# A change to a kernel

A Trainium2 kernel in Tile for eight cores. Each change is traced through the code before it is run; then its result is given, and at the end why.

## The inputs

From the reference program:

~~~python
kernel_name = 'mk_seq_postln_d1_jaxref_r8_d86d16'
_drawn_inputs = setup_float32
def setup_float32(seed: int=0):
    np.random.seed(seed)
    _w = jnp.asarray
    def _L0_attn_setup():
        import jax, jax.numpy as jnp
        import numpy as np
        B, S, D_IN, D_H = (8, 512, 128, 128)
        def _uniform(k, shape, bound):
            return jax.random.uniform(k, shape, jnp.float32, -bound, bound)
        def log_g(v):
            return jnp.where(v >= 0, jnp.log(jnp.where(v >= 0, v + 0.5, 1.0)), -jax.nn.softplus(-v))
        key = jax.random.key(0)
        ks = jax.random.split(key, 5)
        stdv = 1.0 / np.sqrt(D_IN)
        x = jax.random.normal(ks[0], (B, S, D_IN), jnp.float32)
        Wz = _uniform(ks[1], (D_H, D_IN), stdv)
        bz = _uniform(ks[2], (D_H,), stdv)
        Wh = _uniform(ks[3], (D_H, D_IN), stdv)
        bh = _uniform(ks[4], (D_H,), stdv)
        return {'x': x, 'Wz': Wz, 'bz': bz, 'Wh': Wh, 'bh': bh}
    _L0_attn_in = _L0_attn_setup()
    def _L0_ffn_setup():
        import jax, jax.numpy as jnp
        import numpy as np
        B, T, E, C, H, G = (2, 256, 8, 128, 256, 16)
        key = jax.random.key(0)
        ks = jax.random.split(key, 7)
        return {'hidden_states': jax.random.normal(ks[0], (B, T, C), jnp.float32), 'w_red': jax.random.normal(ks[1], (C, G), jnp.float32) * 0.02, 'wg': jax.random.normal(ks[2], (E, G), jnp.float32), 'W1': jax.random.normal(ks[3], (E, C, H), jnp.float32) * 0.02, 'b1': jax.random.normal(ks[4], (E, H), jnp.float32) * 0.02, 'W2': jax.random.normal(ks[5], (E, H, C), jnp.float32) * 0.02, 'b2': jax.random.normal(ks[6], (E, C), jnp.float32) * 0.02}
    _L0_ffn_in = _L0_ffn_setup()
    _d = {'L0_attn_x': _L0_attn_in['x'], 'L0_attn_Wz': _L0_attn_in['Wz'], 'L0_attn_bz': _L0_attn_in['bz'], 'L0_attn_Wh': _L0_attn_in['Wh'], 'L0_attn_bh': _L0_attn_in['bh'], 'L0_ffn_w_red': _L0_ffn_in['w_red'], 'L0_ffn_wg': _L0_ffn_in['wg'], 'L0_ffn_W1': _L0_ffn_in['W1'], 'L0_ffn_b1': _L0_ffn_in['b1'], 'L0_ffn_W2': _L0_ffn_in['W2'], 'L0_ffn_b2': _L0_ffn_in['b2']}
    _x0 = _d['L0_attn_x']
    _d['L0_attn_x'] = jax.random.normal(jax.random.fold_in(jax.random.key(0), 1), (8, 512, 128), dtype=_x0.dtype)
    del _x0
    return _d
def setup_float32(seed=0):
    import zlib
    import numpy as np
    out = dict(_drawn_inputs(seed))
    spreads = {}
    factors = {'L0_attn_bz': 8.0,
     'L0_ffn_w_red': 8.0,
     'L0_ffn_wg': 8.0,
     'L0_ffn_W1': 8.0,
     'L0_ffn_b1': 8.0,
     'L0_ffn_W2': 8.0,
     'L0_ffn_b2': 8.0}
    for name, (base, spread) in spreads.items():
        noise = np.random.default_rng([zlib.crc32(name.encode()), seed]).standard_normal(out[name].shape)
        drawn = base * np.exp(spread * noise) if base else spread * noise
        out[name] = jnp.asarray(drawn.astype(out[name].dtype))
    for name, factor in factors.items():
        out[name] = (out[name] * factor).astype(out[name].dtype)
    return out
def setup_inputs():
    return {k: jnp.asarray(v).astype(jnp.bfloat16) for k, v in setup_float32(0).items()}
~~~

## The kernel

This version passes the check below. Lines that stand in the diff are not repeated here, as marked.

~~~python
# ... lines 1 to 4 stand in the diff
ALU = mybir.AluOpType
ACTF = mybir.ActivationFunctionType
AX = mybir.AxisListType
EPS = 1e-5
BIG = 1e30
def input_shard_spec():
    return {"L0_attn_x": (("core_a", "core_b", "hbm"), None, None)}
def kernel(tc, ins, outs):
    nc = tc.nc
    V, A, G, P = nc.vector, nc.scalar, nc.gpsimd, nc.tensor
    x = ins["L0_attn_x"]
    Wz, bz, Wh, bh = (ins["L0_attn_" + k] for k in ("Wz", "bz", "Wh", "bh"))
    w_red, wg, W1, b1, W2, b2 = (
        ins["L0_ffn_" + k] for k in ("w_red", "wg", "W1", "b1", "W2", "b2")
    )
    out = outs[0]
    with (
        tc.sbuf_pool(name="sb", bufs=1) as sb,
        tc.psum_pool(name="ps", bufs=1) as ps,
        tc.manual_schedule(),
    ):
        dums = {}
# ... lines 27 to 34 stand in the diff
        wgs = sb.tile([8, 16], BF16, name="wgs")
        w1 = sb.tile([128, 8, 128, 2], BF16, name="w1")
# ... lines 37 to 48 stand in the diff
            return t
        def diag(src, fill, name):
            t = sb.tile([128, 128], BF16, name=name)
            G.affine_select(out=t[:], in_=src[:], compare_op=ALU.is_equal, fill=fill, base=0,
                            pattern=[[-1, 128]], channel_multiplier=1)
# ... lines 54 to 60 stand in the diff
        G.dma_start(out=bias[:, 1:2], in_=bh[:].rearrange("(p o) -> p o", o=1))
        mhalf = const(G, [128, 2], F32, -0.5, "mhalf")
        identf = sb.tile([8, 8], F32, name="identf")
        V.tensor_copy(identf[:], ident[0:8, 0:8])
# ... lines 65 to 71 stand in the diff
        for o in (0, 4):
            G.affine_select(out=nb[:], in_=nb[:], compare_op=ALU.not_equal, fill=0.0, base=-o,
                            pattern=[[-1, 4]], channel_multiplier=1)
        b2a = const(V, [128, 2, 128], BF16, 0.0, "b2a")
# ... lines 76 to 81 stand in the diff
        load(b2a[32:40], b2[:, None, :].to_broadcast([8, 2, 128]))
        load(
# ... lines 84 to 98 stand in the diff
            if tag not in dums:
                ndum[0] += 1
                pd = bank(tag, [128, 512], F32, f"pd{ndum[0]}")
                dums[tag] = pd
# ... lines 103 to 356 stand in the diff
            G.iota(iota40[:, o : o + 8], pattern=[[1, 8]], base=0, channel_multiplier=0,
# ... lines 358 to 422 stand in the diff
~~~

## The check

Each version is built for the chip and then run in the instruction-level simulator with its race detector on. The run must end, and the outputs must be finite and agree with the reference within bounds. A version can fail by a data race, a semaphore race, a deadlock, NaN or inf, wrong values, a read of memory that it has not written, or a refusal by the build. The simulator fills memory that was never written with NaN and refuses most reads of bytes that still belong to an earlier tile. Tile gives a tile its slot at its first write; tiles of one tag take their slots in the order in which the code first writes them, while other ready work may be reordered; a deadlock over slots is found when the kernel is built.

## Change 1, to the kernel above

~~~diff
--- before.py
+++ after.py
@@ -1,4 +1,9 @@
 from concourse import mybir
+from concourse.libnrt import (
+    PhysicalAddress,
+    get_dma_mask_from_physical,
+    logical_to_physical_core_id,
+)
 F32 = mybir.dt.float32
 BF16 = mybir.dt.bfloat16
 U32 = mybir.dt.uint32
@@ -27,8 +32,7 @@
         def bank(tag, shape, dt, name):
             dums.pop(tag, None)
             return ps.tile(shape, dt, name=name, tag=tag, bufs=1)
-        xin = sb.tile([128, 2, 2, 128], BF16, name="xin")
-        xr = x[0, :, :].rearrange("(h p j) c -> h p j c", h=2, j=2)
+        xin = sb.tile([128, 4, 128], BF16, name="xin")
         wzh = sb.tile([128, 2, 128], BF16, name="wzh")
         bias = sb.tile([128, 2], BF16, name="bias")
         wred = sb.tile([128, 16], BF16, name="wred")
@@ -37,12 +41,12 @@
         w2 = sb.tile([128, 8, 2, 128], BF16, name="w2")
         def load(o, i):
             nc.sync.dma_start(out=o, in_=i)
-        load(xin[:, 0], xr[0])
+        load(xin[:, 0], x[0, 0:128, :])
         load(wzh[:, 1], Wh[:, :])
         load(wzh[:, 0], Wz[:, :])
+        load(xin[:, 1:4], x[0, 128:512, :].rearrange("(t p) c -> p t c", p=128))
+        load(bias[:, 0:1], bz[:].rearrange("(p o) -> p o", o=1))
         load(wred[:], w_red[:, :])
-        load(bias[:, 0:1], bz[:].rearrange("(p o) -> p o", o=1))
-        load(xin[:, 1], xr[1])
         def const(eng, shape, dt, val, name):
             t = sb.tile(shape, dt, name=name)
             eng.memset(t[:], val)
@@ -54,7 +58,7 @@
             return t
         warm = const(V, [128, 1], F32, 0.0, "warm")
         dz = const(V, [128, 512], BF16, 0.0, "dz")
-        A.activation(warm[:], warm[:], ACTF.Sigmoid)
+        A.activation(warm[:], warm[:], ACTF.Gelu)
         one = const(G, [128, 128], BF16, 1.0, "one")
         ident = diag(one, 0.0, "ident")
         G.dma_start(out=wgs[:], in_=wg[:, :])
@@ -65,7 +69,8 @@
         cb = sb.tile([128, 128], BF16, name="cb")
         V.tensor_scalar(cb[:], ident[:], -1.0 / 128, None, ALU.add)
         cf = sb.tile([128, 136], F32, name="cf")
-        V.tensor_copy(cf[:, 0:128], cb[:])
+        V.tensor_scalar(cf[:, 0:128], cb[:], 0.25, None, ALU.mult)
+        wrx = sb.tile([128, 8], F32, name="wrx")
         big = const(V, [8, 16], F32, 1e4, "big")
         b1a = const(V, [128, 4, 128, 2], BF16, 0.0, "b1a")
         nb = const(G, [8, 4], F32, -BIG, "nb")
@@ -76,6 +81,7 @@
         four = const(V, [128, 128], BF16, 4.0, "four")
         onehot = const(V, [128, 4, 128], BF16, 0.0, "onehot")
         epsb = const(V, [128, 1], F32, (EPS / 128.0) ** 0.5, "epsb")
+        half = const(V, [128, 1], F32, 0.5, "half")
         iota40 = sb.tile([128, 40], F32, name="iota40")
         load(w1[:].rearrange("c e q k -> c e (q k)"), W1[:, :, :].rearrange("e c h -> c e h"))
         load(b1a[32:40].rearrange("e p q k -> e p (q k)"), b1[:, None, :].to_broadcast([8, 4, 256]))
@@ -84,15 +90,18 @@
             w2[:].rearrange("q e k c -> q e (k c)"),
             W2[:, :, :].rearrange("e (q k) c -> q e (k c)", k=2),
         )
-        xT = sb.tile([128, 2, 128, 2], BF16, name="xT")
-        xTf = sb.tile([128, 2, 128, 2], F32, name="xTf")
-        H = sb.tile([128, 2, 128, 2], F32, name="H")
-        bsc = sb.tile([128, 4], F32, name="bsc")
+        xT = sb.tile([128, 512], BF16, name="xT")
+        xTf = sb.tile([128, 512], F32, name="xTf")
+        H = sb.tile([128, 512], F32, name="H")
+        CH = (slice(0, 128), slice(128, 384), slice(384, 512))
+        def ts(t):
+            return slice(128 * t, 128 * t + 128)
+        bsc = sb.tile([128, 3], F32, name="bsc")
         wT = sb.tile([128, 2, 128], BF16, name="wT")
-        gate = [{}, {}]
+        gate = [{}, {}, {}]
         ndum = [0]
         def copy(eng, o, i):
-            (A.copy if eng is A else V.tensor_copy)(o, i)
+            (A.copy if eng is A else eng.tensor_copy)(o, i)
         def dummy(tag, n, cols=128):
             if n == 0:
                 return
@@ -103,254 +112,211 @@
             pd = dums[tag]
             for _ in range(n):
                 P.matmul(pd[:, 0:cols], lhsT=dz[:, 0:128], rhs=dz[:, 0:cols], start=True, stop=True)
-        def xpose(h):
-            px = bank(f"b{h}", [128, 2, 128], BF16, f"px{h}")
-            for j in range(2):
-                P.transpose(px[:, j], xin[:, h, j], ident[:])
-            copy((V, A)[h], xT[:, h], px[:].rearrange("d j p -> d p j"))
-        def proj(h, which=((1, "p"), (0, "z"))):
-            rhs = xT[:, h].rearrange("d p j -> d (p j)")
-            for i, name in which:
-                tag = ("c0", "c1", "b2", "b3")[2 * h + 1 - i]
-                kp = bank(tag, [128, 256], F32, f"kp{h}{name}")
-                gate[h][name] = kp
-                P.matmul(kp[:], lhsT=wT[:, i], rhs=rhs, start=True, stop=True)
-        def gates_act(h):
-            kp, kz = gate[h]["p"], gate[h]["z"]
-            for n in ("sg", "zs", "a", "g", "b"):
-                gate[h][n] = sb.tile([128, 256], F32, name=f"{n}{h}")
-            A.activation(gate[h]["sg"][:], kp[:], ACTF.Sigmoid, bias=bsc[:, 1:2])
-            A.activation(gate[h]["zs"][:], kz[:], ACTF.Sigmoid, bias=bsc[:, 0:1])
-            A.activation(gate[h]["a"][:], kz[:], ACTF.Sigmoid, bias=bsc[:, 2:3], scale=-1.0)
-        def gates_dve(h, i):
-            g = gate[h]
-            if i == 0:
-                V.scalar_tensor_tensor(g["g"][:], g["p"][:], bsc[:, 3:4], g["sg"][:], ALU.add, ALU.max)
+        def xpose(lo, hi, tag):
+            px = bank(tag, [128, hi - lo, 128], BF16, f"px{lo}")
+            for t in range(lo, hi):
+                P.transpose(px[:, t - lo], xin[:, t], ident[:])
+            return px
+        def proj(c, i, name, dst):
+            gate[c][name] = dst
+            P.matmul(dst, lhsT=wT[:, i], rhs=xT[:, CH[c]], start=True, stop=True)
+        def gt(c, n):
+            if n not in gate[c]:
+                w = CH[c].stop - CH[c].start
+                gate[c][n] = sb.tile([128, w], F32, name=f"{n}{c}")[:]
+            return gate[c][n]
+        def g_th(c):
+            A.activation(gt(c, "th"), gate[c]["p"], ACTF.Tanh, bias=bsc[:, 1:2], scale=0.25)
+        def g_tz(c):
+            A.activation(gt(c, "tz"), gate[c]["z"], ACTF.Tanh, bias=bsc[:, 0:1], scale=0.5)
+        def g_a(c):
+            A.activation(gt(c, "a"), gate[c]["tz"], ACTF.Identity, bias=half[:], scale=-0.5)
+        def g_u(c):
+            V.scalar_tensor_tensor(gt(c, "u"), gate[c]["p"], bsc[:, 2:3], gate[c]["th"], ALU.add, ALU.max)
+        def g_tp(c, eng):
+            eng.tensor_scalar(gt(c, "tp"), gate[c]["tz"], 1.0, None, ALU.add)
+        def g_b(c):
+            V.scalar_tensor_tensor(gt(c, "b"), gate[c]["u"], 1.0, gate[c]["tp"], ALU.add, ALU.mult)
+        def scan(c):
+            o = CH[c].start
+            V.tensor_tensor_scan(
+                H[:, CH[c]], gate[c]["a"], gate[c]["b"], H[:, o - 1 : o] if o else 2.0, ALU.mult, ALU.add
+            )
+        land = nc.dram_tensor("land", [8, 512, 128], BF16)
+        S = {}
+        def buf(name, shape, dt=F32):
+            return sb.tile(shape, dt, name=name)
+        lga = buf("lga", [128, 4, 8])
+        mxa = buf("mxa", [128, 4, 8])
+        ixa = buf("ixa", [128, 4, 8], U32)
+        ssqa = buf("ssqa", [128, 4])
+        rstda = buf("rstda", [128, 4])
+        wa = buf("wa", [128, 4, 2])
+        junk = buf("junk", [128, 2, 128])
+        x1a = buf("x1a", [128, 4, 128], BF16)
+        Da = buf("Da", [128, 4, 2, 128], BF16)
+        oha = buf("oha", [128, 512], BF16)
+        xma = [buf(f"xm{c}", [128, 2, CH[c].stop - CH[c].start], BF16) for c in range(3)]
+        gha = [buf(f"gh{c}", [128, 8, CH[c].stop - CH[c].start], BF16) for c in range(3)]
+        za = buf("za", [128, 4, 128])
+        sta = buf("sta", [128, 4, 6])
+        mva = buf("mva", [128, 4, 2])
+        r2a = buf("r2a", [128, 4])
+        ota = [buf(f"ot{t}", [128, 128], BF16) for t in range(4)]
+        def chunk(t):
+            c = (0, 1, 1, 2)[t]
+            o = 128 * t - CH[c].start
+            return c, slice(o, o + 128)
+        def yc(t, tag):
+            S["psy", t] = bank(tag, [128, 136], F32, f"psy{t}")
+            P.matmul(S["psy", t][:, 0:128], lhsT=xT[:, ts(t)], rhs=cb[:], start=True, stop=False)
+        def yr(t):
+            P.matmul(S["psy", t][:, 128:136], lhsT=xTf[:, ts(t)], rhs=wrx[:], start=False, stop=False)
+        def yh(t):
+            P.matmul(S["psy", t][:], lhsT=H[:, ts(t)], rhs=cf[:], start=False, stop=True)
+        def logits(t):
+            V.tensor_copy(lga[:, t], S["psy", t][:, 128:136])
+        def square(t):
+            A.activation(junk[:, t % 2], S["psy", t][:, 0:128], ACTF.Square, scale=128.0 ** -0.5,
+                         bias=epsb[:], accum_out=ssqa[:, t : t + 1])
+        def rstd(lo, hi):
+            G.tensor_tensor(rstda[:, lo:hi], ssqa[:, lo:hi], mhalf[:, 0 : hi - lo], ALU.pow)
+        def argmax(tt):
+            for t in tt:
+                V.max(mxa[:, t], lga[:, t])
+            for t in tt:
+                V.max_index(ixa[:, t], mxa[:, t], lga[:, t])
+        def mask(t, s, eng):
+            if s == 0:
+                eng.tensor_scalar(Da[:, t, 0], ident4[:], ixa[:, t, 0:1], None, ALU.is_gt)
             else:
-                V.tensor_tensor(g["b"][:], g["g"][:], g["zs"][:], ALU.mult)
-        def scan(h):
-            init = 0.5 if h == 0 else H[:, 0, 127, 1:2]
-            V.tensor_tensor_scan(
-                H[:, h].rearrange("d p j -> d (p j)"), gate[h]["a"][:], gate[h]["b"][:],
-                init, ALU.mult, ALU.add,
-            )
-        every = [sb.tile([128, 8, 256], BF16, name=f"every{h}") for h in range(2)]
-        ots = [sb.tile([128, 256], BF16, name=f"ot{h}") for h in range(2)]
-        S = [{}, {}]
-        def T(h, name, shape, dt=F32):
-            t = sb.tile(shape, dt, name=f"{name}_{h}")
-            S[h][name] = t
-            return t
-        def yc(h, j):
-            if h == 0:
-                S[h]["psy", j] = bank(("b0", "c2")[j], [128, 136], F32, f"psy0{j}")[:]
+                eng.tensor_scalar(Da[:, t, 1], identb[:], ixa[:, t, 0:1], None, ALU.is_le)
+        def hot(t, eng):
+            eng.tensor_scalar(onehot[:, t, 0:40], iota40[:], ixa[:, t, 0:1], None, ALU.is_equal)
+        def ohT(lo, hi, tag, eng):
+            pso = bank(tag, [128, hi - lo, 128], F32, f"pso{lo}")
+            for t in range(lo, hi):
+                P.matmul(pso[:, t - lo], lhsT=onehot[:, t], rhs=ident[:], start=True, stop=True)
+            copy(eng, oha[:, 128 * lo : 128 * hi], pso[:].rearrange("e j t -> e (j t)"))
+        def x1mul(t, eng):
+            o, i, r = x1a[:, t], S["psy", t][:, 0:128], rstda[:, t : t + 1]
+            if eng is A:
+                A.activation(o, i, ACTF.Copy, scale=r)
             else:
-                if j == 0:
-                    S[h]["t"] = bank("b1", [128, 2, 136], F32, "psy1")
-                S[h]["psy", j] = S[h]["t"][:, j]
-            P.matmul(S[h]["psy", j][:, 0:128], lhsT=xT[:, h, :, j], rhs=cb[:], start=True, stop=False)
-        def yr(h, j):
-            P.matmul(S[h]["psy", j][:, 128:136], lhsT=xTf[:, h, :, j], rhs=cf[:, 128:136],
-                     start=False, stop=False)
-        def yh(h, j):
-            P.matmul(S[h]["psy", j], lhsT=H[:, h, :, j], rhs=cf[:], start=False, stop=True)
-        def logits(h):
-            lg = T(h, "lg", [128, 2, 8])
-            for j in range(2):
-                V.tensor_copy(lg[:, j], S[h]["psy", j][:, 128:136])
-        def squares(h):
-            psy = [S[h]["psy", j] for j in range(2)]
-            ssq = T(h, "ssq", [128, 2])
-            junk = T(h, "junk", [128, 2, 128])
-            rstd = T(h, "rstd", [128, 2])
-            if h == 0:
-                for j in range(2):
-                    A.activation(junk[:, j], psy[j][:, 0:128], ACTF.Square, scale=128.0 ** -0.5,
-                                 bias=epsb[:], accum_out=ssq[:, j : j + 1])
-                    G.tensor_tensor(rstd[:, j : j + 1], ssq[:, j : j + 1], mhalf[:, 0:1], ALU.pow)
-            else:
-                bst = T(h, "bst", [128, 2, 6])
-                bmv = T(h, "bmv", [128, 2, 2])
-                for j in range(2):
-                    V.bn_stats(bst[:, j], psy[j][:, 0:128])
-                for j in range(2):
-                    V.bn_aggr(bmv[:, j], bst[:, j])
-                V.tensor_scalar(ssq[:], bmv[:, :, 1], EPS, None, ALU.add)
-                G.tensor_tensor(rstd[:], ssq[:], mhalf[:], ALU.pow)
-        def argmax(h):
-            lg = S[h]["lg"]
-            mx = T(h, "mx", [128, 2, 8])
-            ix = T(h, "ix", [128, 2, 8], U32)
-            for j in range(2):
-                V.max(mx[:, j], lg[:, j])
-            for j in range(2):
-                V.max_index(ix[:, j], mx[:, j], lg[:, j])
-        def masks(h):
-            ix = S[h]["ix"]
-            D = T(h, "D", [128, 2, 2, 128], BF16)
-            for j in range(2):
-                V.tensor_scalar(D[:, j, 0], ident4[:], ix[:, j, 0:1], None, ALU.is_gt)
-                V.tensor_scalar(D[:, j, 1], identb[:], ix[:, j, 0:1], None, ALU.is_le)
-        def hot(h, eng):
-            ix = S[h]["ix"]
-            for j in range(2):
-                eng.tensor_scalar(onehot[:, 2 * h + j, 0:40], iota40[:], ix[:, j, 0:1], None, ALU.is_equal)
-        def ohT(h, eng):
-            pso = bank(("c3", "b2")[h], [128, 2, 128], F32, f"pso{h}")
-            oh = T(h, "oh", [128, 256], BF16)
-            for j in range(2):
-                P.matmul(pso[:, j], lhsT=onehot[:, 2 * h + j], rhs=ident[:], start=True, stop=True)
-            copy(eng, oh[:], pso[:].rearrange("e j t -> e (j t)"))
-        def x1mul(h):
-            psy, rstd = [S[h]["psy", j] for j in range(2)], S[h]["rstd"]
-            x1 = T(h, "x1", [128, 2, 128], BF16)
-            for j in range(2):
-                if h == 0:
-                    A.activation(x1[:, j], psy[j][:, 0:128], ACTF.Copy, scale=rstd[:, j : j + 1])
-                else:
-                    V.tensor_scalar(x1[:, j], psy[j][:, 0:128], rstd[:, j : j + 1], None, ALU.mult)
-        def xmask_pe(h, j):
-            x1, D = S[h]["x1"], S[h]["D"]
-            if j == 0:
-                T(h, "xm", [128, 2, 256], BF16)
-                if h == 0:
-                    S[h]["px"] = [bank(t, [128, 2, 128], F32, f"psx{t}")[:] for t in ("b2", "b3")]
-                else:
-                    t = bank("b3", [128, 2, 2, 128], F32, "psx1")
-                    S[h]["px"] = [t[:, 0], t[:, 1]]
-            P.matmul(S[h]["px"][j], lhsT=x1[:, j], rhs=D[:, j].rearrange("t s u -> t (s u)"),
+                V.tensor_scalar(o, i, r, None, ALU.mult)
+        def xmask_pe(t, tag):
+            S["px", t] = bank(tag, [128, 2, 128], F32, f"psx{t}")
+            P.matmul(S["px", t][:], lhsT=x1a[:, t], rhs=Da[:, t].rearrange("t s u -> t (s u)"),
                      start=True, stop=True)
-        def xmask_out(h, j, eng):
-            copy(eng, S[h]["xm"][:, :, j * 128 : (j + 1) * 128], S[h]["px"][j])
-        def score_a(h):
-            lg, rstd, mx = (S[h][k] for k in ("lg", "rstd", "mx"))
-            nh = T(h, "nh", [128, 2])
-            bi = T(h, "bi", [128, 2])
-            th = T(h, "th", [128, 2, 8])
-            G.tensor_scalar(nh[:], rstd[:], -0.5, None, ALU.mult)
-            G.tensor_tensor(bi[:], mx[:, :, 0], nh[:], ALU.mult)
-            G.tensor_scalar(bi[:], bi[:], -1.0, None, ALU.mult)
-            for j in range(2):
-                A.activation(th[:, j], lg[:, j], ACTF.Tanh,
-                             bias=bi[:, j : j + 1], scale=nh[:, j : j + 1])
-        def score_b(h):
-            th, ix = S[h]["th"], S[h]["ix"]
-            sr = T(h, "sr", [128, 2])
-            m = T(h, "m", [128, 2, 2])
-            w = T(h, "w", [128, 2, 2])
-            V.tensor_scalar(th[:], th[:], 1.0, None, ALU.add)
-            V.tensor_scalar(m[:, :, 0], ix[:, :, 0], 4.0, None, ALU.is_lt)
-            V.reciprocal(th[:], th[:])
-            V.tensor_scalar(m[:, :, 1], ix[:, :, 0], 4.0, None, ALU.is_ge)
-            V.tensor_reduce(sr[:], th[:], AX.X, ALU.add)
-            V.tensor_scalar(sr[:], sr[:], 2.0, -8.0, ALU.mult, ALU.add)
-            V.reciprocal(sr[:], sr[:])
-            V.tensor_tensor(w[:], m[:], sr[:, :, None].to_broadcast([128, 2, 2]), ALU.mult)
-        def l1(h, p):
-            oh, xm = S[h]["oh"], S[h]["xm"]
-            gh = S[h].get("gh") or T(h, "gh", [128, 8, 256], BF16)
-            p1 = bank(f"c{p}", [128, 2, 256], F32, f"p1_{h}{p}")
+        def xmask_out(t, eng):
+            c, sl = chunk(t)
+            copy(eng, xma[c][:, :, sl], S["px", t][:])
+        th = buf("th", [128, 4, 8])
+        sr = buf("sr", [128, 4])
+        msel = buf("msel", [128, 4, 2])
+        def score_a(lo, hi):
+            n, r = hi - lo, slice(lo, hi)
+            G.tensor_tensor(th[:, r], mxa[:, r, 0:1].to_broadcast([128, n, 8]), lga[:, r], ALU.subtract)
+            G.tensor_tensor(th[:, r], th[:, r], rstda[:, r, None].to_broadcast([128, n, 8]), ALU.mult)
+            A.activation(th[:, r], th[:, r], ACTF.Tanh, scale=0.5)
+        def score_b(lo, hi):
+            n, r = hi - lo, slice(lo, hi)
+            V.tensor_scalar(th[:, r], th[:, r], 1.0, None, ALU.add)
+            V.tensor_scalar(msel[:, r, 0], ixa[:, r, 0], 4.0, None, ALU.is_lt)
+            V.reciprocal(th[:, r], th[:, r])
+            V.tensor_scalar(msel[:, r, 1], ixa[:, r, 0], 4.0, None, ALU.is_ge)
+            V.tensor_reduce(sr[:, r], th[:, r], AX.X, ALU.add)
+            V.tensor_scalar(sr[:, r], sr[:, r], 2.0, -8.0, ALU.mult, ALU.add)
+            V.reciprocal(sr[:, r], sr[:, r])
+            V.tensor_tensor(wa[:, r], msel[:, r], sr[:, r, None].to_broadcast([128, n, 2]), ALU.mult)
+        def l1(c, p):
+            xm, n = xma[c], CH[c].stop - CH[c].start
+            p1 = bank(f"c{p}", [128, 2, n], F32, f"p1_{c}{p}")
             for k in range(2):
                 P.matmul(p1[:, k], lhsT=w1[:, p, :, k], rhs=xm[:, 0], start=True, stop=False)
                 P.matmul(p1[:, k], lhsT=w1[:, 4 + p, :, k], rhs=xm[:, 1], start=False, stop=False)
-                P.matmul(p1[:, k], lhsT=b1a[:, p, :, k], rhs=oh[:], start=False, stop=True)
-            A.activation(gh[:, 2 * p : 2 * p + 2], p1[:], ACTF.Gelu)
-        def l2(h, j, lo, hi):
-            oh, gh = S[h]["oh"], S[h]["gh"]
-            js = slice(j * 128, (j + 1) * 128)
+                P.matmul(p1[:, k], lhsT=b1a[:, p, :, k], rhs=oha[:, CH[c]], start=False, stop=True)
+            A.activation(gha[c][:, 2 * p : 2 * p + 2], p1[:], ACTF.Gelu)
+        def l2(t, tag, lo=0, hi=8):
+            c, sl = chunk(t)
             if lo == 0:
-                p2 = bank(f"b{h + 2 * j}", [128, 2, 128], F32, f"p2_{h}{j}")
-                S[h]["p2", j] = p2
-                P.matmul(p2[:], lhsT=oh[:, js], rhs=b2a[:], start=True, stop=False)
-            p2 = S[h]["p2", j]
+                S["p2", t] = bank(tag, [128, 2, 128], F32, f"p2_{t}")
+                P.matmul(S["p2", t][:], lhsT=oha[:, ts(t)], rhs=b2a[:], start=True, stop=False)
             for i in range(lo, hi):
                 p, k = i // 2, i % 2
-                P.matmul(p2[:], lhsT=gh[:, i, js], rhs=w2[:, p::4, k, :], start=False, stop=(i == 7))
-        def ln2_z(h, j, s):
-            w, x1 = S[h]["w"], S[h]["x1"]
-            z, p2 = S[h].get("z") or T(h, "z", [128, 2, 128]), S[h]["p2", j]
-            V.scalar_tensor_tensor(z[:, j], p2[:, s], w[:, j, s : s + 1], z[:, j] if s else x1[:, j],
+                P.matmul(S["p2", t][:], lhsT=gha[c][:, i, sl], rhs=w2[:, p::4, k, :], start=False,
+                         stop=(i == 7))
+        def l2s(t, s, tag):
+            c, sl = chunk(t)
+            ps_ = bank(tag, [128, 128], F32, f"p2_{t}{s}")
+            S["p2", t, s] = ps_
+            P.matmul(ps_[:], lhsT=oha[:, ts(t)], rhs=b2a[:, s], start=True, stop=False)
+            for i in range(8):
+                p, k = i // 2, i % 2
+                P.matmul(ps_[:], lhsT=gha[c][:, i, sl], rhs=w2[:, p + 4 * s, k, :], start=False,
+                         stop=(i == 7))
+        def ln2_z(t, s):
+            p2 = S["p2", t, s][:] if ("p2", t, s) in S else S["p2", t][:, s]
+            V.scalar_tensor_tensor(za[:, t], p2, wa[:, t, s : s + 1], za[:, t] if s else x1a[:, t],
                                    ALU.mult, ALU.add)
-        def ln2_st(h, j):
-            st = S[h].get("st") or T(h, "st", [128, 2, 6])
-            V.bn_stats(st[:, j], S[h]["z"][:, j])
-        def ln2_ag(h, j):
-            mv = S[h].get("mv") or T(h, "mv", [128, 2, 2])
-            V.bn_aggr(mv[:, j], S[h]["st"][:, j])
-        def ln2_r(h, j):
-            r2 = S[h].get("r2") or T(h, "r2", [128, 2])
-            V.tensor_scalar(r2[:, j : j + 1], S[h]["mv"][:, j, 1:2], EPS, None, ALU.add)
-            G.tensor_tensor(r2[:, j : j + 1], r2[:, j : j + 1], mhalf[:, 0:1], ALU.pow)
-        def ln2(h):
-            ln2_z(h, 0, 0)
-            ln2_z(h, 0, 1)
-            ln2_st(h, 0)
-            ln2_ag(h, 0)
-            ln2_r(h, 0)
-            ln2_z(h, 1, 0)
-            ln2_z(h, 1, 1)
-            ln2_st(h, 1)
-            ln2_ag(h, 1)
-            ln2_r(h, 1)
-            norm2(h, 0)
-            norm2(h, 1)
-        def norm2(h, j):
-            z, mv, r2 = (S[h][k] for k in ("z", "mv", "r2"))
-            V.tensor_scalar(ots[h][:, j * 128 : (j + 1) * 128], z[:, j], mv[:, j, 0:1],
-                            r2[:, j : j + 1], ALU.subtract, ALU.mult)
-        def wtrans(i, tag, eng):
+        def ln2_st(t):
+            V.bn_stats(sta[:, t], za[:, t])
+            V.bn_aggr(mva[:, t], sta[:, t])
+            V.tensor_scalar(r2a[:, t : t + 1], mva[:, t, 1:2], EPS, None, ALU.add)
+            G.tensor_tensor(r2a[:, t : t + 1], r2a[:, t : t + 1], mhalf[:, 0:1], ALU.pow)
+        def norm2(t):
+            V.tensor_scalar(ota[t][:], za[:, t], mva[:, t, 0:1], r2a[:, t : t + 1],
+                            ALU.subtract, ALU.mult)
+        def route(arm, src, dst):
+            base = arm.logical - arm.logical % 8
+            a, b = (logical_to_physical_core_id(base + r) for r in (src, dst))
+            return PhysicalAddress.from_phys(b), get_dma_mask_from_physical(a, b)
+        def send(cc, t):
+            for arm in tc.SwitchCoreId([mybir.EngineType.Pool, mybir.EngineType.SP], n=128):
+                rank = arm.logical % 8
+                if rank:
+                    pa, mask = route(arm, rank, 0)
+                    cc.remote_dma(land[rank, ts(t), :], ota[t][:], remote_sem=cc.sems[t],
+                                  local_sem=cc.sems[4 + t], pid=pa.pnc, routing_id=pa.rid,
+                                  dma_engine_mask=mask)
+                    if t == 3:
+                        for q in range(4):
+                            cc.wait_inc(cc.sems[4 + q], mask.bit_count(), acquire_for_writing=[ota[q][:]],
+                                        block_collective=True)
+                else:
+                    if t == 0:
+                        cc.wait_entry_barrier(synchronizes=[land[:]])
+                    total = sum(route(arm, r, 0)[1].bit_count() for r in range(1, 8))
+                    cc.wait_inc(cc.sems[t], total, acquire=[land[:, ts(t), :]])
+                    nc.sync.dma_start(
+                        out=out[1:8, ts(t), :].rearrange("r (a t) c -> r a (t c)", t=8),
+                        in_=land[1:8, ts(t), :].rearrange("r (a t) c -> r a (t c)", t=8),
+                    )
+        def own(t):
+            A.dma_start(out=out[0, ts(t), :], in_=ota[t][:])
+        def wtrans(i, tag):
             pw = bank(tag, [128, 128], BF16, f"pw{i}")
             P.transpose(pw[:], wzh[:, i], ident[:])
-            copy(eng, wT[:, i], pw[:])
+            if i:
+                A.activation(wT[:, 1], pw[:], ACTF.Copy, scale=2.0)
+            else:
+                V.tensor_copy(wT[:, 0], pw[:])
+        wsq = buf("wgsq", [8, 16])
+        wss = buf("wgssq", [8, 1])
+        wgn = buf("wgn", [8, 16])
+        wrT = buf("wrT", [16, 128])
+        wgT = buf("wgT", [16, 8])
         dummy("c0", 3, 512)
         dummy("c0", 2)
-        xpose(0)
+        px = xpose(0, 1, "b0")
+        V.tensor_copy(xT[:, 0:128], px[:, 0])
         dummy("c0", 2)
-        wtrans(1, "b2", A)
+        wtrans(1, "b2")
         dummy("c0", 3)
-        wtrans(0, "b3", V)
-        proj(0, ((1, "p"),))
-        sq = sb.tile([8, 16], F32, name="wgsq")
-        ssq = sb.tile([8, 1], F32, name="wgssq")
-        wgn = sb.tile([8, 16], F32, name="wgn")
-        wrT = sb.tile([16, 128], F32, name="wrT")
-        wgT = sb.tile([16, 8], F32, name="wgT")
-        A.activation(sq[:], wgs[:], ACTF.Square, accum_out=ssq[:])
-        G.tensor_tensor(ssq[:], ssq[:], mhalf[0:8, 0:1], ALU.pow)
-        G.tensor_copy(xTf[:, 0], xT[:, 0])
-        G.tensor_copy(b1a[0:8].rearrange("e p q k -> e p (q k)"), nb[:, :, None].to_broadcast([8, 4, 256]))
-        V.tensor_copy(bsc[:, 1:2], bias[:, 1:2])
-        V.tensor_scalar(bsc[:, 3:4], bias[:, 1:2], 0.5, None, ALU.add)
-        pr = bank("c3", [16, 128], F32, "pr")
-        P.matmul(pr[:], lhsT=wred[:], rhs=cb[:], start=True, stop=True)
-        proj(0, ((0, "z"),))
-        V.tensor_copy(bsc[:, 0:1], bias[:, 0:1])
-        V.tensor_scalar(bsc[:, 2:3], bias[:, 0:1], -1.0, None, ALU.mult)
-        gates_act(0)
-        V.tensor_copy(wrT[:], pr[:])
-        V.scalar_tensor_tensor(wgn[:], big[:], ssq[:, 0:1], wgs[:], ALU.min, ALU.mult)
-        yc(0, 0)
-        yc(0, 1)
-        pg = bank("b2", [16, 8], F32, "pg")
-        P.transpose(pg[:], wgn[:], identf[:])
-        gates_dve(0, 0)
-        V.tensor_copy(wgT[:], pg[:])
-        xpose(1)
-        pwr = bank("c3", [128, 8], F32, "pwr")
-        dummy("b3", 2)
-        P.matmul(pwr[:], lhsT=wrT[:], rhs=wgT[:], start=True, stop=True)
-        gates_dve(0, 1)
-        V.tensor_copy(cf[:, 128:136], pwr[:])
-        scan(0)
-        dummy("b3", 4)
-        proj(1)
-        yr(0, 0)
-        yr(0, 1)
-        dummy("b1", 4)
-        yh(0, 0)
-        yh(0, 1)
-        dummy("b1", 22)
-        G.tensor_copy(xTf[:, 1], xT[:, 1])
+        wtrans(0, "b3")
+        kp = bank("c2", [128, 128], F32, "kp0p")
+        proj(0, 1, "p", kp[:])
+        A.activation(wsq[:], wgs[:], ACTF.Square, accum_out=wss[:])
         for o in (0, 32):
             if o == 0:
                 G.memset(iota40[:], -1.0)
@@ -358,65 +324,147 @@
                    allow_small_or_imprecise_dtypes=True)
         ident4 = diag(four, 0.0, "ident4")
         identb = diag(four, 1e9, "identb")
-        gates_act(1)
-        gates_dve(1, 0)
-        gates_dve(1, 1)
+        G.tensor_copy(xTf[:, 0:128], xT[:, 0:128])
+        G.tensor_tensor(wss[:], wss[:], mhalf[0:8, 0:1], ALU.pow)
+        G.tensor_copy(b1a[0:8].rearrange("e p q k -> e p (q k)"), nb[:, :, None].to_broadcast([8, 4, 256]))
+        V.tensor_scalar(bsc[:, 1:2], bias[:, 1:2], 0.5, None, ALU.mult)
+        V.tensor_scalar(bsc[:, 2:3], bias[:, 1:2], 2.0, None, ALU.mult)
+        kz = bank("c1", [128, 128], F32, "kp0z")
+        proj(0, 0, "z", kz[:])
+        g_th(0)
+        V.tensor_scalar(bsc[:, 0:1], bias[:, 0:1], 0.5, None, ALU.mult)
+        g_tz(0)
+        g_a(0)
+        px = xpose(1, 4, "b1")
+        A.copy(xT[:, 128:512], px[:].rearrange("d j p -> d (j p)"))
+        V.scalar_tensor_tensor(wgn[:], big[:], wss[:, 0:1], wgs[:], ALU.min, ALU.mult)
+        g_u(0)
+        pr = bank("c3", [16, 128], F32, "pr")
+        P.matmul(pr[:], lhsT=wred[:], rhs=cb[:], start=True, stop=True)
+        pg = bank("b2", [16, 8], F32, "pg")
+        P.transpose(pg[:], wgn[:], identf[:])
+        V.tensor_copy(wrT[:], pr[:])
+        V.tensor_copy(wgT[:], pg[:])
+        g_tp(0, V)
+        g_b(0)
+        yc(0, "b0")
+        pwr = bank("c3", [128, 8], F32, "pwr")
+        P.matmul(pwr[:], lhsT=wrT[:], rhs=wgT[:], start=True, stop=True)
+        scan(0)
+        V.tensor_copy(wrx[:], pwr[:])
+        V.tensor_scalar(cf[:, 128:136], pwr[:], 0.25, None, ALU.mult)
+        kp = bank("c2", [128, 256], F32, "kp1p")
+        proj(1, 1, "p", kp[:])
+        kz = bank("c1", [128, 256], F32, "kp1z")
+        proj(1, 0, "z", kz[:])
+        G.tensor_copy(xTf[:, 128:512], xT[:, 128:512])
+        yr(0)
+        yh(0)
+        k2 = bank("c3", [128, 2, 128], F32, "kp2")
+        proj(2, 1, "p", k2[:, 0])
+        proj(2, 0, "z", k2[:, 1])
+        g_th(1)
         logits(0)
-        squares(0)
+        square(0)
+        rstd(0, 1)
+        argmax((0,))
+        g_tz(1)
+        mask(0, 0, V)
+        mask(0, 1, V)
+        hot(0, G)
+        g_tp(1, G)
+        g_u(1)
+        x1mul(0, A)
+        g_a(1)
+        dummy("b1", 8)
+        xmask_pe(0, "b2")
+        xmask_out(0, A)
+        ohT(0, 1, "b3", V)
+        g_b(1)
         scan(1)
-        argmax(0)
-        masks(0)
-        hot(0, G)
-        x1mul(0)
-        for j in range(2):
-            yc(1, j)
-            yr(1, j)
-            yh(1, j)
-            xmask_pe(0, j)
-        xmask_out(0, 0, V)
-        xmask_out(0, 1, A)
-        ohT(0, A)
         l1(0, 0)
+        l1(0, 1)
+        for t, tag in ((1, "b1"), (2, "b0")):
+            yc(t, tag)
+            yr(t)
+            yh(t)
+        square(1)
+        square(2)
+        rstd(1, 3)
+        l1(0, 2)
+        l1(0, 3)
         logits(1)
-        squares(1)
-        argmax(1)
-        masks(1)
-        x1mul(1)
-        hot(1, V)
-        l1(0, 1)
-        l1(0, 2)
-        xmask_pe(1, 0)
-        xmask_pe(1, 1)
-        xmask_out(1, 0, V)
-        xmask_out(1, 1, V)
-        l1(0, 3)
-        ohT(1, V)
-        l2(0, 0, 0, 6)
-        l2(0, 1, 0, 6)
+        logits(2)
+        argmax((1, 2))
+        mask(1, 0, V)
+        mask(1, 1, V)
+        mask(2, 0, G)
+        mask(2, 1, G)
+        x1mul(1, V)
+        x1mul(2, V)
+        xmask_pe(1, "b2")
+        xmask_pe(2, "b1")
+        hot(1, G)
+        hot(2, G)
+        xmask_out(1, V)
+        xmask_out(2, V)
+        l2(0, "b0", 0, 8)
+        ohT(1, 3, "b3", V)
+        g_th(2)
+        g_tz(2)
+        g_a(2)
+        g_u(2)
+        g_tp(2, G)
         l1(1, 0)
-        l2(0, 0, 6, 8)
-        l2(0, 1, 6, 8)
-        score_a(0)
-        score_a(1)
-        score_b(0)
-        score_b(1)
+        g_b(2)
+        scan(2)
         l1(1, 1)
+        score_a(0, 3)
+        score_b(0, 3)
+        yc(3, "b2")
+        yr(3)
+        yh(3)
+        square(3)
+        rstd(3, 4)
+        logits(3)
+        argmax((3,))
+        mask(3, 0, V)
+        mask(3, 1, V)
+        hot(3, G)
+        x1mul(3, V)
         l1(1, 2)
+        xmask_pe(3, "b1")
+        xmask_out(3, V)
+        ohT(3, 4, "b3", V)
         l1(1, 3)
-        outr = out[:, :, :].rearrange("r (h p j) c -> h p r (j c)", h=2, j=2)
-        with tc.collective(
-            replica_groups=[list(range(8))], shared_outs=[every[0][:], every[1][:]], sems=2
-        ) as cc:
-            def send(h):
-                cc.remote_dma_broadcast_einops(
-                    every[h][:], ots[h][:], remote_sem=cc.sems[h], repeat="R p f -> S p R f"
-                )
-                cc.wait_inc(cc.sems[h], 16, acquire=[every[h][:]])
-                nc.sync.dma_start(out=outr[h], in_=every[h][:])
-            ln2(0)
-            send(0)
-            l2(1, 0, 0, 6)
-            l2(1, 0, 6, 8)
-            l2(1, 1, 0, 8)
+        score_a(3, 4)
+        def ln2(t):
+            ln2_z(t, 0)
+            ln2_z(t, 1)
+            ln2_st(t)
+        ln2(0)
+        score_b(3, 4)
+        norm2(0)
+        with tc.collective(replica_groups=[list(range(8))], shared_outs=[land[:]], sems=8) as cc:
+            send(cc, 0)
+            l1(2, 0)
+            l1(2, 1)
+            l1(2, 2)
+            l1(2, 3)
+            l2(1, "b2")
             ln2(1)
-            send(1)
+            norm2(1)
+            send(cc, 1)
+            l2(2, "b1")
+            ln2(2)
+            norm2(2)
+            send(cc, 2)
+            own(0)
+            own(1)
+            l2s(3, 0, "b0")
+            l2s(3, 1, "b3")
+            ln2(3)
+            own(2)
+            norm2(3)
+            send(cc, 3)
+            own(3)
~~~

### Trace

1. Hunks in order.
 - Imports: three libnrt helpers.
 - `xin` becomes [128, 4, 128] and the loads go by 128-token tiles. Bias and `w_red` loads are reordered.
 - `warm` uses Gelu.
 - `cf[:, 0:128]` is scaled by 0.25; `wrx` and `half` are new.
 - `xT`, `xTf`, `H` become [128, 512], cut by `CH` into 128, 256 and 128 columns. `bsc` shrinks to 3 columns.
 - Helpers are rewritten per tile t and per chunk c. PSUM tags stay b0-b3 and c0-c3, each with bufs=1.
 - The collective becomes a gather into DRAM `land` on rank 0, with 8 semaphores.
 - The main sequence is rewritten, including `k2 = bank("c3", ...)` for chunk 2.

2. Gate arithmetic. `wtrans(1)` scales Wh by 2, so p = 2v without bias. `th` = tanh(0.25p + 0.5bh) is tanh of half the biased v, and `u` = max(p + 2bh, th). Then u + 1 equals 2·max(v + 0.5, sigmoid(v)). `tp` = 1 + tz is 2z, so `b` = 4·z·g. `a` = 0.5 - 0.5·tz = 1 - z. The initial value 2.0 is 4·0.5, so H holds 4h. `cf` carries 0.25 in columns 0:128 and, by `V.tensor_scalar(cf[:, 128:136], pwr[:], 0.25, ...)`, in 128:136. The unscaled x path reads `wrx`. The scale closes on both paths.

3. Scan seams. Chunk 1 starts from `H[:, 127:128]` and chunk 2 from `H[:, 383:384]`, each written by the scan before it in V's order. Closed.

4. Score. `th` = tanh(0.5·rstd·(mx - lg)). 2/(1 + t) - 1 = exp(-(mx - lg)·rstd), and eight of these sum to 2·sum - 8, as `score_b` writes. `rstd(1, 3)` needs two columns of `mhalf`, which is [128, 2]. Closed.

5. Engines and PSUM shapes. G only receives SBUF operands, `tz`, `ixa`, `lga`, `mxa`, `rstda`, `xT` among them. Every `copy` out of PSUM is on A or V. The largest new PSUM tile is `p1` for chunk 1, 2·256·4 = 2048 bytes, exactly one bank. `k2` is 1024 bytes. In `psy`, `yc` starts the bank with start=True over 128 columns and `yr` follows with start=False on 128:136. The Trainium skill says the first flag clears bits for the whole bank, so `yr` overwrites. Closed.

6. Can the bits of `k2` be spoiled? `proj(2, 1, ...)` and `proj(2, 0, ...)` both start in one bank, but the first is a single complete matmul. The skill says clearing removes bits, not data. Closed.

7. Slots. Each tag has one slot, so a new tile's first write has to wait for the old tile's last access. Walk each tag in written order.
 - b0: `px0` copied; `psy0` last read by `x1mul(0, A)`; `psy2` last read by `x1mul(2, V)`; `p2_0` read in `ln2(0)`; then `l2s(3, 0, "b0")`. Consistent.
 - b1: `px` for tiles 1 to 3, the dummy, `psy1` until `x1mul(1, V)`, then `xmask_pe(2, "b1")`, `xmask_pe(3, "b1")`, `l2(2, "b1")`. Each follows the previous read.
 - b2: `pw1`, `pg`, `psx0`, `psx1`, `psy3`, `p2_1`. Consistent.
 - b3: `pw0`, `pso0`, `pso1`, `pso3`, `p2_31`. Consistent.
 - c0: dummies, never read, then `l1`.
 - c1: `kp0z` read by `g_tz(0)`, `kp1z` read by `g_tz(1)`, both before the next tile.
 - c2: `kp0p` last read by `g_u(0)`, `kp1p` by `g_u(1)`, then `l1(0, 2)`. Consistent.

8. Tag c3. `pr` is read by the `wrT` copy and `pwr` by `wrx` and `cf`. Next comes `k2 = bank("c3", [128, 2, 128], F32, "kp2")`, written by `proj(2, 1, "p", k2[:, 0])` and `proj(2, 0, "z", k2[:, 1])`. Its readers are `g_th(2)`, `g_tz(2)` and `g_u(2)`. These stand after `ohT(1, 3, "b3", V)`. Before them stands `l1(0, 3)`, whose `bank(f"c{p}", ...)` with p = 3 is again "c3". Does p1_03 ask for the slot before kp2 is finished with it? Yes: in written order three reads of kp2 are still to come.

9. Follow the engines in written order.
 - P reaches `l1(0, 3)`, and its first matmul waits for kp2's slot.
 - The slot is free only after `g_th(2)` and `g_tz(2)` on A and `g_u(2)` on V.
 - A has `A.activation(gha[c][:, 2 * p : 2 * p + 2], p1[:], ACTF.Gelu)` of `l1(0, 3)` before `g_th(2)`, and that Gelu needs the waiting matmul.
 - So A waits for P, and P waits for A. V cannot help either: `xmask_out(1, V)` before `g_u(2)` needs `xmask_pe(1, "b2")`, which is behind the same matmul on P.

10. Could reordering break the ring? `g_th(2)` needs only kp2 and `bsc`, so a scheduler free to hoist it could. The pool stands under `tc.manual_schedule()`, whose name points to the written order. The removed sequence keeps every tag's reads ahead of its next tile: `pso0` on c3 is copied by `ohT(0, A)` before `l1(0, 3)`, and psy01 on c2 is read by `x1mul(0)` before `l1(0, 2)`. The new order breaks that only at c3. The exact freedom of manual scheduling is not printed, which leaves some doubt.

11. Collective, briefly. Each rank other than 0 sends tile t into `land[rank, ts(t), :]` with `cc.sems[t]`, and rank 0 waits for the sum of the seven mask bit counts before reading `land[1:8]`. Local semaphores 4 to 7 are waited on at t == 3. The counts agree. Non-root ranks write only `out[0]` locally; which rank's output is compared is not printed. Any such fault would come later than step 9.

12. Weighing. The arithmetic, operand placement and gather counts close. The c3 ring is met first, at scheduling of `l1(0, 3)`, and holds for all cores if written order is kept. The forecast is a slot deadlock found at the build, with the remaining doubt on whether the three kp2 readers may be hoisted.

Verdict before the run: it deadlocks (chance of passing: 17 in 100).

### Result

The version deadlocked.

~~~text
concourse.bass_interp.DeadlockException: Deadlock detected!
Tile p1_03_348 (needed by I-349, InstMatmult from kernel.py::236) is waiting for a slot of tag 'c3' of pool 'ps' (bufs=1); all of that tag's slots are held by kp2_273.
If the tiles on a line above must be live at the same time, raise bufs= for their tag or give some of them another tag.
Core 0, ins I-350, InstMatmult from kernel.py::237 deadlocked waiting for instruction I-349, InstMatmult from kernel.py::236 to start in instruction I-350
Core 0, ins I-351, InstMatmult from kernel.py::238 deadlocked waiting for instruction I-350, InstMatmult from kernel.py::237 to start in instruction I-351
Core 0, ins I-352, InstMatmult from kernel.py::236 deadlocked waiting for instruction I-351, InstMatmult from kernel.py::238 to start in instruction I-352
Core 0, ins I-353, InstMatmult from kernel.py::237 deadlocked waiting for instruction I-351, InstMatmult from kernel.py::238 to start in instruction I-353
Core 0, ins I-353, InstMatmult from kernel.py::237 deadlocked waiting for instruction I-352, InstMatmult from kernel.py::236 to start in instruction I-353
Core 0, ins I-354, InstMatmult from kernel.py::238 deadlocked waiting for instruction I-351, InstMatmult from kernel.py::238 to start in instruction I-354
Core 0, ins I-354, InstMatmult from kernel.py::238 deadlocked waiting for instruction I-353, InstMatmult from kernel.py::237 to start in instruction I-354
Core 0, ins I-355, InstActivation from kernel.py::239 deadlocked waiting for instruction I-354, InstMatmult from kernel.py::238 to complete in instruction I-355
Core 0, ins I-355, InstActivation from kernel.py::239 deadlocked waiting for instruction I-351, InstMatmult from kernel.py::238 to complete in instruction I-355
Core 0, ins I-369, InstMatmult from kernel.py::209 deadlocked waiting for instruction I-354, InstMatmult from concourse/kernel
~~~

## Trying a fix

Steps 8 to 10 found this fault: p1_03_348, first written by I-349, wants the one slot of 'c3' held by kp2_273, whose readers come later. The repair must end kp2's life before p1_03 or start it after; projecting just before `g_th(2)` does so without moving any ScalarE or VectorE operation.

~~~diff
--- before.py
+++ after.py
@@ -361,7 +361,4 @@
         yr(0)
         yh(0)
-        k2 = bank("c3", [128, 2, 128], F32, "kp2")
-        proj(2, 1, "p", k2[:, 0])
-        proj(2, 0, "z", k2[:, 1])
         g_th(1)
         logits(0)
@@ -411,4 +408,7 @@
         l2(0, "b0", 0, 8)
         ohT(1, 3, "b3", V)
+        k2 = bank("c3", [128, 2, 128], F32, "kp2")
+        proj(2, 1, "p", k2[:, 0])
+        proj(2, 0, "z", k2[:, 1])
         g_th(2)
         g_tz(2)
~~~

Tag c3 now runs pr, pwr, p1_03, kp2, p1_13, p1_23, and each tile's last read is written before the next tile's first write. xT is never rewritten, so the later projections read the same values, and no bank or byte is added. A walk of the other seven tags finds no second ring. What remains is the gather into land, its entry barrier in one arm and its semaphore counts, which the deadlock kept from being run. Chance of passing: 72 in 100.

The patched version passed the check.

The run confirms that the slot ring is gone and that the gather into `land` passes the check; the patched version was not run on a chip. The patch cures the fault for the check, giving up the early issue of chunk 2's projections. The cause's "must end kp2's life before p1_03 or start it after" is too strong: another tag would also do. `p1_03` could take c0, as `p1_00` is read by then.

## Why change 1 failed

The deciding rule, given in step 7, is that a tag with bufs=1 gives its slot to the next tile only after the last access to the current one. Before the change c3 held `pr`, `pwr` and `pso0` ahead of `l1(0, 3)`, and `ohT(0, A)` copied `pso0` out first. The projections of the second half used b2 and b3, so no unread projection stood on c3.

On a chip. The build stops while the instructions are being ordered, so no program exists and nothing reaches a chip.

The trace in hindsight. The forecast was right, and steps 8 and 9 decided it. The result settles the doubt in step 10, which rested on a guess about `tc.manual_schedule()`: the readers were not hoisted past the waiting matmul. Step 7's "b3: `pw0`, `pso0`, `pso1`, `pso3`, `p2_31`. Consistent." holds, and so does step 9's remark on V. Step 11 left open which rank's output is compared; the patched version has the same gather and passed.

To carry over. When a change holds a tile of a one-slot tag for later reads, list every tile of that tag in written order, including tags built by an f-string in a helper, and check that no access to a tile has to wait, through its data or through the order of its engine, for the next tile's first write. Outside a `tc.block()`, If or loop, writing every access ahead of that first write is the simple way to be sure.
